# A change to a kernel

A Trainium2 kernel in Tile. Each change is traced through the code before it is run; then its result is given, and at the end why.

## The inputs

From the reference program:

~~~python
kernel_name = 'mk_sandwich_d1_jaxref_r4_e9ebc0'
_drawn_inputs = setup_inputs
def setup_inputs(seed: int=0):
    np.random.seed(seed)
    _w = jnp.asarray
    def _L0_attn_setup():
        import jax, jax.numpy as jnp
        import numpy as np
        B, S, HIDDEN = (2, 512, 1024)
        TP = 2
        PART = HIDDEN // TP
        NUM_HEADS = 16 // TP
        HEAD_DIM = PART // NUM_HEADS
        MASKED_BIAS = -10000.0
        key = jax.random.key(seed)
        k_x, k_wq, k_bq, k_wo, k_bo = jax.random.split(key, 5)
        x = jax.random.normal(k_x, (B, S, HIDDEN), dtype=jnp.float32)
        w_qkv = jax.random.normal(k_wq, (3 * PART, HIDDEN), dtype=jnp.float32) * 0.02
        b_qkv = jax.random.normal(k_bq, (3 * PART,), dtype=jnp.float32) * 0.02
        w_o = jax.random.normal(k_wo, (HIDDEN, PART), dtype=jnp.float32) * 0.02
        b_o = jax.random.normal(k_bo, (HIDDEN,), dtype=jnp.float32) * 0.02
        return {'x': x, 'w_qkv': w_qkv, 'b_qkv': b_qkv, 'w_o': w_o, 'b_o': b_o}
    _L0_attn_in = _L0_attn_setup()
    def _L0_ffn_setup():
        import jax, jax.numpy as jnp
        import numpy as np
        RANKS = (8, 16, 32, 64)
        TOPK = 1
        SCALING = 1.0 / 4
        key = jax.random.key(seed)
        ks = jax.random.split(key, 7)
        D_IN, D_OUT, MAX_R, N_RANKS = (1024, 1024, 64, len(RANKS))
        B_, S_ = (4, 512)
        return {'hidden_states': jax.random.normal(ks[0], (B_, S_, D_IN), jnp.float32), 'W': jax.random.normal(ks[1], (D_OUT, D_IN), jnp.float32) * 0.02, 'b': jax.random.normal(ks[2], (D_OUT,), jnp.float32) * 0.02, 'A': jax.random.normal(ks[3], (MAX_R, D_IN), jnp.float32) * 0.02, 'B': jnp.zeros((D_OUT, MAX_R), jnp.float32) + jax.random.normal(ks[4], (D_OUT, MAX_R), jnp.float32) * 0.02, 'gate_w': jax.random.normal(ks[5], (N_RANKS, D_IN), jnp.float32) * 0.02, 'gate_b': jax.random.normal(ks[6], (N_RANKS,), jnp.float32) * 0.02}
    _L0_ffn_in = _L0_ffn_setup()
    _d = {'L0_attn_x': _L0_attn_in['x'], 'L0_attn_w_qkv': _L0_attn_in['w_qkv'], 'L0_attn_b_qkv': _L0_attn_in['b_qkv'], 'L0_attn_w_o': _L0_attn_in['w_o'], 'L0_attn_b_o': _L0_attn_in['b_o'], 'L0_ffn_W': _L0_ffn_in['W'], 'L0_ffn_b': _L0_ffn_in['b'], 'L0_ffn_A': _L0_ffn_in['A'], 'L0_ffn_B': _L0_ffn_in['B'], 'L0_ffn_gate_w': _L0_ffn_in['gate_w'], 'L0_ffn_gate_b': _L0_ffn_in['gate_b']}
    _x0 = _d['L0_attn_x']
    _d['L0_attn_x'] = jax.random.normal(jax.random.fold_in(jax.random.key(seed), 1), (8, 512, 1024), dtype=_x0.dtype)
    del _x0
    return _d
def setup_inputs(seed=0):
    import zlib
    import numpy as np
    out = dict(_drawn_inputs(seed))
    spreads = {}
    factors = {'L0_ffn_b': 3.238, 'L0_ffn_gate_b': 22.242}
    for name, (base, spread) in spreads.items():
        noise = np.random.default_rng([zlib.crc32(name.encode()), seed]).standard_normal(out[name].shape)
        drawn = base * np.exp(spread * noise) if base else spread * noise
        out[name] = jnp.asarray(drawn.astype(out[name].dtype))
    for name, factor in factors.items():
        out[name] = (out[name] * factor).astype(out[name].dtype)
    return out
~~~

## The kernel

This version passes the check below.

~~~python
from contextlib import ExitStack
import concourse.bass as bass
import concourse.tile as tile
from concourse import mybir, bass_isa
from concourse._compat import with_exitstack
F32 = mybir.dt.float32
F16 = mybir.dt.float16
I32 = mybir.dt.int32
AF = mybir.ActivationFunctionType
ALU = mybir.AluOpType
AX = mybir.AxisListType
PSUM = bass.MemoryType.PSUM
DRAM = bass.MemoryType.DRAM
EPS = 1e-5
BIG = 1e30
TINY = 2.0 ** -20
@with_exitstack
def kernel_body(
    ctx: ExitStack,
    tc: tile.TileContext,
    x: bass.AP,
    wqkv: bass.AP,
    bqkv: bass.AP,
    wo: bass.AP,
    bo: bass.AP,
    wf: bass.AP,
    bf: bass.AP,
    ag: bass.AP,
    bl: bass.AP,
    gb: bass.AP,
    jinv: bass.AP,
    rinv: bass.AP,
    out: bass.AP,
):
    nc = tc.nc
    P = 128
    NB, S, D = x.shape
    NT = S // P
    KC = D // P
    NP = 4
    R = 64
    G = 4
    cp = ctx.enter_context(tc.tile_pool(name="const", bufs=1))
    wp = ctx.enter_context(tc.tile_pool(name="wts", bufs=1))
    fp = ctx.enter_context(tc.tile_pool(name="f4", bufs=1))
    hp = ctx.enter_context(tc.tile_pool(name="half", bufs=1))
    sp = ctx.enter_context(tc.tile_pool(name="small", bufs=4))
    dp = ctx.enter_context(tc.tile_pool(name="dram", bufs=1, space=DRAM))
    pmm = ctx.enter_context(tc.tile_pool(name="pmm", bufs=3, space=PSUM))
    ps2 = ctx.enter_context(tc.tile_pool(name="ps2", bufs=2, space=PSUM))
    pav = ctx.enter_context(tc.tile_pool(name="pav", bufs=1, space=PSUM))
    uid = [0]
    def T(pool, shape, dt, tag, bufs=None):
        uid[0] += 1
        kw = {} if bufs is None else {"bufs": bufs}
        return pool.tile(shape, dt, tag=tag, name=f"{tag}_{uid[0]}", **kw)
    cols = cp.tile([P, 192], F32, tag="cols", name="cols")
    ncol = [0]
    def C(shape, dt, name):
        if len(shape) == 2 and shape[1] <= 12:
            ncol[0] += shape[1]
            assert ncol[0] <= 192
            return cols[:, ncol[0] - shape[1] : ncol[0]]
        return cp.tile(shape, dt, tag=name, name=name)
    def small(w, tag):
        return T(sp, [P, w], F32, tag)
    S_STEP, AV_LAG = 20, 64
    V, A, G_, PE, SY = nc.vector, nc.scalar, nc.gpsimd, nc.tensor, nc.sync
    mask = C([P, S], F32, "mask")
    G_.memset(mask, 0.0)
    G_.affine_select(
        out=mask[:, S - P :], in_=mask[:, S - P :], pattern=[[-1, P]],
        compare_op=ALU.is_ge, fill=-BIG, base=0, channel_multiplier=1,
    )
    bq_raw = C([P, 12], F32, "bq_raw")
    SY.dma_start(out=bq_raw, in_=bqkv)
    bq_abs = C([P, 12], F32, "bq_abs")
    V.tensor_scalar(bq_abs, bq_raw, -1.0, None, ALU.mult)
    V.tensor_tensor(bq_abs, bq_abs, bq_raw, ALU.max)
    V.tensor_scalar(bq_abs, bq_abs, 2.0 ** -10, None, ALU.mult)
    mhalf = C([P, 1], F32, "mhalf")
    G_.memset(mhalf, -0.5)
    def pow2(m, pref):
        n = m.shape[1]
        r = C([P, n], F32, pref + "_r")
        G_.partition_all_reduce(r, m, P, bass_isa.ReduceOp.max)
        V.tensor_scalar(r, r, TINY, None, ALU.max)
        p = C([P, n], F32, pref + "_p")
        V.tensor_scalar(p.bitcast(I32), r.bitcast(I32), 0x7F800000, None, ALU.bitwise_and)
        i = C([P, n], F32, pref + "_i")
        V.tensor_scalar(i.bitcast(I32), p.bitcast(I32), -1, 254 << 23, ALU.mult, ALU.add)
        return p, i
    def absmax(dst, src):
        V.tensor_reduce(dst, src, AX.X, ALU.max, apply_absolute_value=True)
    def split(dst_hi, dst_lo, src, scale):
        A.activation(dst_hi, src, AF.Copy, scale=scale)
        V.scalar_tensor_tensor(dst_lo, src, scale, dst_hi, ALU.mult, ALU.subtract)
    w = {}
    def new_weights():
        w["A"] = T(wp, [P, 2, KC, S], F16, "wA")
        w["B"] = T(wp, [P, 2, 4, KC, P], F16, "wB")
        w["C"] = T(wp, [P, 2, 4, KC, P], F16, "wC")
    new_weights()
    w["O"] = T(wp, [P, 2, NP, D], F16, "wO")
    bq = C([P, 8], F32, "bq")
    esc = C([P, NP], F32, "esc")
    nesc = C([P, NP], F32, "nesc")
    bv = C([P, NP], F32, "bv")
    qk_p, qk_s, vs = {}, {}, {}
    def load_x(b, t):
        xt = T(fp, [P, D], F32, "f4", 4)
        SY.dma_start(out=xt, in_=x[b, t * P : (t + 1) * P, :])
        return xt
    def load_chunk(c):
        st = T(fp, [P, KC, P], F32, "f4", 4)
        SY.dma_start(out=st, in_=wqkv[c])
        return st
    def chunk_max(dst, st, c):
        absmax(dst, st.rearrange("p a b -> p (a b)"))
        V.tensor_tensor(dst, dst, bq_abs[:, c : c + 1], ALU.max)
    def split_qk(c, st):
        pair, isk = c % 4, c // 4
        wt = w["B"] if pair < 2 else w["C"]
        n = (pair % 2) * 2 + isk
        split(wt[:, 0, n], wt[:, 1, n], st, qk_s[c])
    def split_v(j, st):
        split(
            w["A"][:, 0, :, j * P : (j + 1) * P], w["A"][:, 1, :, j * P : (j + 1) * P], st, vs["s"]
        )
    def prep_qk(c):
        pair, isk = c % 4, c // 4
        st = load_chunk(c)
        m = C([P, 1], F32, f"m_{c}")
        chunk_max(m, st, c)
        p, i = pow2(m, f"w{c}")
        qk_s[c] = C([P, 1], F32, f"sw_{c}")
        V.tensor_scalar(qk_s[c], i, 4.0, None, ALU.mult)
        V.tensor_scalar(bq[:, c : c + 1], bq_raw[:, c : c + 1], i, 8.0, ALU.mult, ALU.mult)
        split_qk(c, st)
        qk_p[c] = p
        if isk:
            V.tensor_scalar(esc[:, pair : pair + 1], p, qk_p[pair], 1.0 / 64, ALU.mult, ALU.mult)
            V.tensor_scalar(nesc[:, pair : pair + 1], esc[:, pair : pair + 1], -1.0, None, ALU.mult)
    def prep_v():
        m4 = C([P, 4], F32, "m_v4")
        sts = []
        for j in range(4):
            st = load_chunk(8 + j)
            chunk_max(m4[:, j : j + 1], st, 8 + j)
            sts.append(st)
        m = C([P, 1], F32, "m_v")
        V.tensor_reduce(m, m4, AX.X, ALU.max)
        p, i = pow2(m, "wv")
        vs["i"] = i
        vs["s"] = C([P, 1], F32, "sw_v")
        V.tensor_scalar(vs["s"], i, 4.0, None, ALU.mult)
        V.tensor_scalar(bv, bq_raw[:, 8:12], i, 8.0, ALU.mult, ALU.mult)
        for j in range(4):
            split_v(j, sts[j])
    def reload_weights():
        new_weights()
        for c in range(8):
            split_qk(c, load_chunk(c))
        for j in range(4):
            split_v(j, load_chunk(8 + j))
    bo_s = C([P, D], F32, "bo_s")
    eps_a = C([P, 1], F32, "eps_a")
    def prep_o():
        m4 = C([P, 4], F32, "m_o4")
        for j in range(4):
            st = T(fp, [P, D], F32, "f4", 4)
            SY.dma_start(out=st, in_=wo[j])
            absmax(m4[:, j : j + 1], st)
        m = C([P, 1], F32, "m_o")
        V.tensor_reduce(m, m4, AX.X, ALU.max)
        p, i = pow2(m, "wo")
        sc = C([P, 1], F32, "sw_o")
        V.tensor_scalar(sc, i, 2.0 ** 13, None, ALU.mult)
        for j in range(4):
            st = T(fp, [P, D], F32, "f4", 4)
            SY.dma_start(out=st, in_=wo[j])
            split(w["O"][:, 0, j, :], w["O"][:, 1, j, :], st, sc)
        sa = C([P, 1], F32, "sa")
        V.tensor_scalar(sa, sc, vs["i"], 8.0, ALU.mult, ALU.mult)
        SY.dma_start(out=bo_s, in_=bo.partition_broadcast(P))
        V.tensor_scalar(bo_s, bo_s, sa, None, ALU.mult)
        V.tensor_scalar(eps_a, sa, sa, EPS, ALU.mult, ALU.mult)
    def ln_stats(halves, eps, mul):
        st6 = T(sp, [P, 2, 6], F32, "st6")
        for k, h in enumerate(halves):
            V.bn_stats(st6[:, k, :], h)
        mv = small(2, "mv")
        V.bn_aggr(mv, st6)
        v = small(1, "lnv")
        if isinstance(eps, float):
            G_.tensor_scalar(v, mv[:, 1:2], eps, None, ALU.add)
        else:
            G_.tensor_tensor(v, mv[:, 1:2], eps, ALU.add)
        y = small(1, "lny")
        G_.tensor_tensor(y, v, mhalf, ALU.pow)
        t = small(1, "lnt")
        G_.tensor_tensor(t, y, y, ALU.mult)
        G_.tensor_tensor(t, t, v, ALU.mult)
        G_.tensor_scalar(t, t, -0.5 * mul, 1.5 * mul, ALU.mult, ALU.add)
        rstd = small(1, "rstd")
        G_.tensor_tensor(rstd, y, t, ALU.mult)
        return mv[:, 0:1], rstd
    def ln_split_T(xt, XT, t, mul):
        mean, rstd = ln_stats((xt[:, : D // 2], xt[:, D // 2 :]), EPS, mul)
        V.tensor_scalar(xt, xt, mean, rstd, ALU.subtract, ALU.mult)
        hl = T(hp, [P, 2, D], F16, "hl", 2)
        A.copy(hl[:, 0, :], xt)
        G_.tensor_tensor(hl[:, 1, :], xt, hl[:, 0, :], ALU.subtract)
        for s in range(2):
            SY.dma_start_transpose(out=XT[:, s, :, t * P : (t + 1) * P], in_=hl[:, s, :])
    def new_XT():
        return T(hp, [P, 2, KC, S], F16, "XT", 2)
    x1 = [[T(dp, [P, D], F32, f"x1_{b}_{t}") for t in range(NT)] for b in range(NB)]
    PASSES = ((0, 0), (0, 1), (1, 0))
    def mm(ps, lhsT, rhs, start, stop):
        tc.keep_in_program_order(PE.matmul(ps, lhsT=lhsT, rhs=rhs, start=start, stop=stop))
    def mm3(ps, lhs, rhs, n):
        for k in range(n):
            for j, (a, b) in enumerate(PASSES):
                mm(ps, lhs(a, k), rhs(b, k), k == 0 and j == 0, k == n - 1 and j == 2)
                yield
    def v_block(st, t):
        XT = st["XT"]
        ps = T(pmm, [P, S], F32, "mm")
        yield from mm3(
            ps, lambda a, k: XT[:, a, k, t * P : (t + 1) * P], lambda b, k: w["A"][:, b, k, :], KC
        )
        vt = T(hp, [P, 2, S], F16, "v", 6)
        A.copy(vt[:, 0, :], ps)
        V.tensor_tensor(vt[:, 1, :], ps, vt[:, 0, :], ALU.subtract)
        st["v"][t] = vt
    def qk_chunk(st, c):
        pair, isk = c % 4, c // 4
        XT = st["XT"]
        wt = w["B"] if pair < 2 else w["C"]
        n = (pair % 2) * 2 + isk
        ps = T(pmm, [P, S], F32, "mm")
        yield from mm3(ps, lambda a, k: wt[:, a, n, k, :], lambda b, k: XT[:, b, k, :], KC)
        o = T(hp, [P, 2, S], F16, "qk", 6)
        A.activation(o[:, 0, :], ps, AF.Identity, bias=bq[:, c : c + 1])
        V.scalar_tensor_tensor(o[:, 1, :], ps, bq[:, c : c + 1], o[:, 0, :], ALU.add, ALU.subtract)
        st["qk"][c] = o
    def softmax_block(st, pair, i, full=None):
        q, k = st["qk"][pair], st["qk"][4 + pair]
        n = NT if full else i + 1
        L = n * P
        s = T(ps2, [P, 2, S], F32, "s")
        for j, (a, b) in enumerate(PASSES):
            for h in range(2):
                r = slice(h * 64, h * 64 + 64)
                mm(s[:, h, :L], q[r, a, i * P : (i + 1) * P], k[r, b, :L], j == 0, j == 2)
        rmax = small(2, "rmax")
        nb = st["nb"][:, pair, i, :]
        rsum = small(2, "rsum")
        rr = small(2, "rr")
        pe = []
        for h in range(2):
            e = T(fp, [P, S], F32, "e", 4)
            if full:
                keep, drop, fill = full
                c0 = S - P - i * P
                V.tensor_tensor(e, s[:, h, :], keep[:, c0 : c0 + S], ALU.mult)
                V.scalar_tensor_tensor(
                    e, drop[:, c0 : c0 + S], fill[:, pair : pair + 1], e, ALU.mult, ALU.add
                )
                V.tensor_reduce(rmax[:, h : h + 1], e, AX.X, ALU.max)
            else:
                V.tensor_tensor_reduce(
                    out=e[:, :L], in0=s[:, h, :L], in1=mask[:, S - L :], scale=1.0, scalar=-3e38,
                    op0=ALU.add, op1=ALU.max, accum_out=rmax[:, h : h + 1],
                )
            pe.append(e)
        V.tensor_scalar(nb, rmax, nesc[:, pair : pair + 1], None, ALU.mult)
        for h in range(2):
            A.activation(
                pe[h][:, :L], pe[h][:, :L], AF.Exp, bias=nb[:, h : h + 1],
                scale=esc[:, pair : pair + 1], accum_out=rsum[:, h : h + 1],
            )
        V.reciprocal(rr, rsum)
        V.tensor_scalar(rr, rr, 1024.0, None, ALU.mult)
        hl = T(hp, [P, NT, 2, 2, P], F16, "phl", 2)
        for h in range(2):
            e3 = pe[h][:, :L].rearrange("p (j f) -> p j f", f=P)
            A.activation(hl[:, :n, h, 0, :], e3, AF.Copy, scale=rr[:, h : h + 1])
            V.scalar_tensor_tensor(
                hl[:, :n, h, 1, :], e3, rr[:, h : h + 1], hl[:, :n, h, 0, :],
                ALU.mult, ALU.subtract,
            )
        PT = T(hp, [P, NT, 2, 2, P], F16, "PT", 4)
        SY.dma_start_transpose(
            out=PT[:, :n].rearrange("p j h s t -> p (j h s) t"),
            in_=hl[:, :n].rearrange("p j h s f -> p (j h s f)"),
        )
        st["PT"][pair, i] = PT
    def av_block(st, pair, i, full=None):
        n = NT if full else i + 1
        if i == 0:
            st["av"] = T(pav, [P, S], F32, "av")
        av, PT = st["av"], st["PT"].pop((pair, i))
        for j in range(n):
            for m, (a, b) in enumerate(PASSES):
                for h in range(2):
                    c0 = pair * P + h * 64
                    mm(
                        av[h * 64 : h * 64 + 64, i * P : (i + 1) * P],
                        st["v"][j][:, a, c0 : c0 + 64], PT[:, j, h, b, :],
                        j == 0 and m == 0, j == n - 1 and m == 2,
                    )
        if i == NT - 1:
            v32 = T(fp, [P, S], F32, "v32", 1)
            A.activation(v32, av, AF.Identity, bias=bv[:, pair : pair + 1], scale=2.0 ** -10)
            VT = T(hp, [P, 2, S], F16, "VT", 6)
            V.tensor_copy(VT[:, 0, :], v32)
            G_.tensor_tensor(VT[:, 1, :], v32, VT[:, 0, :], ALU.subtract)
            st["VT"][pair] = VT
    def o_block(st, b, t):
        a32 = T(fp, [P, D], F32, "a32", 2)
        ps = [T(pmm, [P, S], F32, "mm") for _ in range(2)]
        ts = slice(t * P, (t + 1) * P)
        for p in range(NP):
            for j, (pa, pb) in enumerate(PASSES):
                for h in range(2):
                    mm(
                        ps[h], st["VT"][p][:, pa, ts], w["O"][:, pb, p, h * S : (h + 1) * S],
                        p == 0 and j == 0, p == NP - 1 and j == 2,
                    )
                    yield
        for h in range(2):
            V.tensor_tensor(
                a32[:, h * S : (h + 1) * S], ps[h], bo_s[:, h * S : (h + 1) * S], ALU.add
            )
        mean, rstd = ln_stats((a32[:, :S], a32[:, S:]), eps_a, 1.0)
        xr = T(fp, [P, D], F32, "xr", 2)
        SY.dma_start(out=xr, in_=x[b, ts, :])
        V.tensor_scalar(a32, a32, mean, rstd, ALU.subtract, ALU.mult)
        G_.tensor_tensor(a32, a32, xr, ALU.add)
        SY.dma_start(out=x1[b][t], in_=a32)
    def ln1(st, b, t):
        ln_split_T(load_x(b, t), st["XT"], t, 2.0)
    def max_f():
        m8 = C([P, 8], F32, "m_f8")
        mx = C([P, 5], F32, "m_f")
        for j in range(8):
            st = T(fp, [P, D], F32, "f4", 4)
            SY.dma_start(out=st, in_=wf[j // 4, j % 4])
            absmax(m8[:, j : j + 1], st)
        V.tensor_reduce(mx[:, 0:1], m8, AX.X, ALU.max)
        st = T(fp, [P, KC, R + G], F32, "f4", 4)
        SY.dma_start(out=st, in_=ag)
        V.tensor_reduce(mx[:, 1:2], st[:, :, :R], AX.XY, ALU.max, apply_absolute_value=True)
        V.tensor_reduce(mx[:, 2:3], st[:, :, R:], AX.XY, ALU.max, apply_absolute_value=True)
        st = T(fp, [P, D], F32, "f4", 4)
        SY.dma_start(out=st, in_=bl)
        absmax(mx[:, 3:4], st)
        st = T(fp, [P, D], F32, "f4", 4)
        SY.dma_start(out=st, in_=bf.partition_broadcast(P))
        absmax(mx[:, 4:5], st)
        return pow2(mx, "wf")
    f = {}
    def scales_f():
        p, i = max_f()
        sw = C([P, 1], F32, "sw_f")
        u = C([P, 1], F32, "su_f")
        V.tensor_scalar(sw, i[:, 0:1], 2.0 ** 14, None, ALU.mult)
        V.tensor_scalar(u, i[:, 1:2], i[:, 3:4], 2.0 ** 13, ALU.mult, ALU.mult)
        V.tensor_tensor(sw, sw, u, ALU.min)
        V.tensor_scalar(u, i[:, 4:5], 2.0 ** 23, None, ALU.mult)
        V.tensor_tensor(sw, sw, u, ALU.min)
        f["w"] = sw
        f["a"] = C([P, 1], F32, "sa_f")
        V.tensor_scalar(f["a"], i[:, 1:2], 2.0 ** 10, None, ALU.mult)
        f["g"] = C([P, 1], F32, "sg_f")
        V.tensor_scalar(f["g"], i[:, 2:3], 2.0 ** 10, None, ALU.mult)
        f["gi"] = C([P, 1], F32, "sgi_f")
        V.tensor_scalar(f["gi"], p[:, 2:3], 2.0 ** -15, None, ALU.mult)
        f["b"] = C([P, 1], F32, "sb_f")
        V.tensor_scalar(f["b"], p[:, 1:2], sw, 2.0, ALU.mult, ALU.mult)
        f["bias"] = C([P, 1], F32, "sbias_f")
        V.tensor_scalar(f["bias"], sw, 2.0 ** -9, None, ALU.mult)
        sf = C([P, 1], F32, "sf_f")
        V.tensor_scalar(sf, sw, 32.0, None, ALU.mult)
        f["eps"] = C([P, 1], F32, "eps_f")
        V.tensor_scalar(f["eps"], sf, sf, EPS, ALU.mult, ALU.mult)
        f["gb"] = C([P, NT, G], F32, "gb_f")
        for t in range(NT):
            SY.dma_start(out=f["gb"][:, t, :], in_=gb.partition_broadcast(P))
        f["jinv"] = C([P, R], F32, "jinv_f")
        SY.dma_start(out=f["jinv"], in_=jinv.partition_broadcast(P))
        f["rinv"] = C([P, G], F32, "rinv_f")
        SY.dma_start(out=f["rinv"], in_=rinv.partition_broadcast(P))
    ONE = 2.0 ** 14
    def prep_fx():
        n = KC * (R + G)
        AG = C([P, 2, KC, R + G], F16, "AG")
        B1 = C([P, D], F16, "B1")
        B2 = C([P, D], F16, "B2")
        st = T(fp, [P, KC, R + G], F32, "f4", 4)
        SY.dma_start(out=st, in_=ag)
        split(AG[:, 0, :, :R], AG[:, 1, :, :R], st[:, :, :R], f["a"])
        split(AG[:, 0, :, R:], AG[:, 1, :, R:], st[:, :, R:], f["g"])
        st = T(fp, [P, D], F32, "f4", 4)
        SY.dma_start(out=st, in_=bl)
        A.activation(B1, st, AF.Copy, scale=f["b"])
        G_.memset(B2, 0.0)
        V.scalar_tensor_tensor(B2[:R], st[:R], f["b"][:R], B1[:R], ALU.mult, ALU.subtract)
        st = T(fp, [P, D], F32, "f4", 4)
        SY.dma_start(out=st[64:65, :], in_=bf)
        SY.dma_start(out=st[96:97, :], in_=bf)
        bh = T(hp, [P, D], F16, "hl", 2)
        A.activation(B2[64:65, :], st[64:65, :], AF.Copy, scale=f["bias"][64:65])
        A.activation(bh[96:97, :], st[96:97, :], AF.Copy, scale=f["bias"][96:97])
        V.scalar_tensor_tensor(
            B2[96:97, :], st[96:97, :], f["bias"][96:97], bh[96:97, :], ALU.mult, ALU.subtract
        )
        f.update(AG=AG, B1=B1, B2=B2)
    def prep_f(h):
        wt = T(wp, [P, 2, KC, S], F16, "wA" if h == 0 else "wB")
        for j in range(4):
            st = T(fp, [P, 2, S], F32, "f4", 4)
            SY.dma_start(out=st, in_=wf[h, j].rearrange("p (a o) -> p a o", a=2))
            split(wt[:, 0, 2 * j : 2 * j + 2, :], wt[:, 1, 2 * j : 2 * j + 2, :], st, f["w"])
        f["W", h] = wt
    def ln2(st, b, t):
        xt = T(fp, [P, D], F32, "f4", 4)
        SY.dma_start(out=xt, in_=x1[b][t])
        ln_split_T(xt, st["XT"], t, 32.0)
    def route(st):
        XT = st["XT"]
        ps = T(pav, [P, NT, R + G], F32, "av")
        for t in range(NT):
            for _ in mm3(
                ps[:, t, :], lambda a, k: XT[:, a, k, t * P : (t + 1) * P],
                lambda b, k: f["AG"][:, b, k, :], KC,
            ):
                pass
        g = T(sp, [P, NT, G], F32, "g")
        V.scalar_tensor_tensor(g, ps[:, :, R:], f["gi"], f["gb"], ALU.mult, ALU.add)
        mx = small(NT, "gmx")
        V.tensor_reduce(mx, g, AX.X, ALU.max)
        V.tensor_tensor(g, g, mx.unsqueeze(2).to_broadcast([P, NT, G]), ALU.is_ge)
        V.tensor_tensor(g, g, f["rinv"].unsqueeze(1).to_broadcast([P, NT, G]), ALU.mult)
        iv = small(NT, "giv")
        V.tensor_reduce(iv, g, AX.X, ALU.max)
        xa = T(fp, [P, NT, R], F32, "e", 4)
        V.tensor_tensor(
            xa, f["jinv"].unsqueeze(1).to_broadcast([P, NT, R]),
            iv.unsqueeze(2).to_broadcast([P, NT, R]), ALU.is_gt,
        )
        V.scalar_tensor_tensor(xa, ps[:, :, :R], 2.0 ** -11, xa, ALU.mult, ALU.mult)
        xh = T(hp, [P, 2, NT, P], F16, "phl", 2)
        A.copy(xh[:, 0, :, :R], xa)
        V.tensor_tensor(xh[:, 0, :, R:], xa, xh[:, 0, :, :R], ALU.subtract)
        A.copy(xh[:, 1, :, :R], xa)
        G_.memset(xh[:, 1, :, R:], 0.0)
        G_.memset(xh[:, 1, :, 64:65], ONE)
        G_.memset(xh[:, 1, :, 96:97], ONE)
        XA = T(hp, [P, 2, NT, P], F16, "qk", 6)
        SY.dma_start_transpose(
            out=XA.rearrange("p s t c -> p (s t) c"), in_=xh.rearrange("p s t c -> p (s t c)")
        )
        st["XA"] = XA
    def f_block(st, b, t):
        XT, XA = st["XT"], st["XA"]
        y = T(ps2, [P, 2, S], F32, "s")
        ts = slice(t * P, (t + 1) * P)
        for k in range(KC):
            for j, (pa, pb) in enumerate(PASSES):
                for h in range(2):
                    mm(y[:, h, :], XT[:, pa, k, ts], f["W", h][:, pb, k, :], k == 0 and j == 0, False)
                    yield
        for s, bm in enumerate((f["B1"], f["B2"])):
            for h in range(2):
                mm(y[:, h, :], XA[:, s, t, :], bm[:, h * S : (h + 1) * S], False, s == 1)
                yield
        mean, rstd = ln_stats((y[:, 0, :], y[:, 1, :]), f["eps"], 1.0)
        nmr = small(1, "nmr")
        V.tensor_scalar(nmr, mean, rstd, -1.0, ALU.mult, ALU.mult)
        xr = T(fp, [P, D], F32, "xr", 2)
        SY.dma_start(out=xr, in_=x1[b][t])
        o = T(fp, [P, D], F32, "a32", 2)
        for h in range(2):
            A.activation(o[:, h * S : (h + 1) * S], y[:, h, :], AF.Identity, bias=nmr, scale=rstd)
        G_.tensor_tensor(o, o, xr, ALU.add)
        SY.dma_start(out=out[b, ts, :], in_=o)
    def new_state():
        return dict(XT=new_XT(), v={}, qk={}, PT={}, VT={})
    GRP = 24
    fillers = []
    clock = [0]
    start = {}
    inserts = []
    def add(key, n, gen):
        start[key] = clock[0]
        fillers.append((clock[0], gen))
        clock[0] += n
    def at(time, fn):
        inserts.append((time, len(inserts), fn))
    sa, sf = {}, {}
    def begin_a(b):
        sa[b] = new_state()
        sa[b]["nb"] = nb_all[:, b]
    def begin_f(b):
        sf[b] = dict(XT=new_XT())
    nb_all = C([P, NB, NP, NT, 2], F32, "nb_all")
    def gv(b, t):
        return lambda: v_block(sa[b], t)
    def gq(b, c):
        return lambda: qk_chunk(sa[b], c)
    def go(b, t):
        return lambda: o_block(sa[b], b, t)
    def gf(b, t):
        return lambda: f_block(sf[b], b, t)
    for b in range(NB):
        def qk(p):
            add(("q", b, p), GRP, gq(b, p))
            add(("k", b, p), GRP, gq(b, 4 + p))
        def vv(*ts):
            for t in ts:
                add(("v", b, t), GRP, gv(b, t))
        def oo(*ts):
            for t in ts:
                if b > 0:
                    add(("o", b - 1, t), GRP, go(b - 1, t))
        qk(0); vv(0, 1); qk(1); vv(2, 3); qk(2); oo(0, 1); qk(3); oo(2, 3)
    ffn = [(b, t) for b in range(NB) for t in range(NT)]
    for b, t in ffn[:2]:
        add(("f", b, t), 52, gf(b, t))
    for t in range(NT):
        add(("o", NB - 1, t), GRP, go(NB - 1, t))
    for b, t in ffn[2:]:
        add(("f", b, t), 52, gf(b, t))
    ts_, tav = -100, -100
    for b in range(NB):
        for p in range(NP):
            for i in range(NT):
                ts_ = max(ts_ + S_STEP, start["k", b, p] + GRP + 8)
                at(ts_, lambda b=b, p=p, i=i: softmax_block(sa[b], p, i))
                tav = max(tav + 8, ts_ + AV_LAG, start["v", b, i] + GRP + 8)
                at(tav, lambda b=b, p=p, i=i: av_block(sa[b], p, i))
    for b in range(1, NB):
        t0 = start["q", b - 1, 0]
        n = start["q", b, 0] - t0
        at(t0 + n // 8, lambda b=b: begin_a(b))
        for t in range(NT):
            at(t0 + n // 8 + t * n // 5, lambda b=b, t=t: ln1(sa[b], b, t))
    t0 = start["v", NB - 1, 3] - 24
    at(t0, lambda: begin_f(0))
    for t in range(NT):
        at(t0 + 30 * t, lambda t=t: ln2(sf[0], 0, t))
    t0 = start["v", NB - 1, 3] + GRP
    at(t0, lambda: prep_f(0))
    at(t0 + 24, lambda: prep_f(1))
    at(start["f", 0, 0] - 1, lambda: route(sf[0]))
    for b in range(1, NB):
        t0 = start["f", b - 1, 0] if b > 1 else start["f", 0, 2] - 60
        at(t0, lambda b=b: begin_f(b))
        for t in range(NT):
            at(t0 + 1 + 40 * t, lambda b=b, t=t: ln2(sf[b], b, t))
        at(start["f", b - 1, 3] + 26, lambda b=b: route(sf[b]))
    t0 = start["q", min(1, NB - 1), 0]
    at(t0, prep_o)
    at(t0 + 100, scales_f)
    at(t0 + 200, prep_fx)
    begin_a(0)
    prep_qk(0)
    for t in range(NT):
        ln1(sa[0], 0, t)
    prep_qk(4)
    prep_v()
    for c in (1, 5, 2, 6, 3, 7):
        prep_qk(c)
    inserts.sort(key=lambda z: z[:2])
    pos = 0
    for t0, gen in fillers:
        now = t0
        while pos < len(inserts) and inserts[pos][0] <= now:
            inserts[pos][2]()
            pos += 1
        for _ in gen():
            now += 1
            while pos < len(inserts) and inserts[pos][0] <= now:
                inserts[pos][2]()
                pos += 1
    assert pos == len(inserts)
def kernel(
    L0_attn_x, L0_attn_w_qkv, L0_attn_b_qkv, L0_attn_w_o, L0_attn_b_o, L0_ffn_W, L0_ffn_b,
    L0_ffn_A, L0_ffn_B, L0_ffn_gate_w, L0_ffn_gate_b,
):
    import numpy as _np
    import concourse.bacc as _bacc
    import concourse.tile as _tile
    from concourse import mybir as _mybir
    from concourse.bass_utils import run_bass_kernel_spmd as _run
    c = _np.ascontiguousarray
    x = c(L0_attn_x)
    nb, s, d = x.shape
    f32 = x.dtype
    lay = {
        "x": x,
        "wqkv": c(L0_attn_w_qkv.reshape(12, 128, 8, 128).transpose(0, 3, 2, 1)),
        "bqkv": c(L0_attn_b_qkv.reshape(12, 128).transpose(1, 0)),
        "wo": c(L0_attn_w_o.transpose(1, 0).reshape(4, 128, d)),
        "bo": c(L0_attn_b_o.reshape(1, d)),
        "wf": c(
            L0_ffn_W.reshape(2, 512, 4, 2, 128).transpose(0, 2, 4, 3, 1).reshape(2, 4, 128, d)
        ),
        "bf": c(L0_ffn_b.reshape(1, d)),
        "ag": c(
            _np.concatenate([L0_ffn_A, L0_ffn_gate_w], 0).reshape(68, 8, 128).transpose(2, 1, 0)
        ),
        "bl": c(_np.concatenate([L0_ffn_B.transpose(1, 0)] * 2, 0)),
        "gb": c(L0_ffn_gate_b.reshape(1, 4)),
        "jinv": (1.0 / (_np.arange(64) + 0.5)).astype(f32).reshape(1, 64),
        "rinv": (1.0 / _np.array([8, 16, 32, 64])).astype(f32).reshape(1, 4),
    }
    nc = _bacc.Bacc("TRN2", target_bir_lowering=False, num_devices=1, dynamic_dma_scratch_size=1024)
    arrays, args = {}, []
    for name, a in lay.items():
        arrays[f"in_{name}_dram"] = a
        args.append(
            nc.dram_tensor(
                f"in_{name}_dram", a.shape, _mybir.dt.from_np(a.dtype), kind="ExternalInput"
            ).ap()
        )
    args.append(
        nc.dram_tensor("out_0_dram", (nb, s, d), _mybir.dt.from_np(f32), kind="ExternalOutput").ap()
    )
    with _tile.TileContext(nc) as tc:
        kernel_body(tc, *args)
    r = _run(nc, [arrays], core_ids=[0])
    return r.results[0]["out_0_dram"]
~~~

## The check

Each version is built for the chip and then run in the instruction-level simulator with its race detector on. The run must end, and the outputs must be finite and agree with the reference within bounds. A version can fail by a data race, a semaphore race, a deadlock, NaN or inf, wrong values, a read of memory that it has not written, or a refusal by the build. The simulator fills memory that was never written with NaN and refuses most reads of bytes that still belong to an earlier tile. Tile gives a tile its slot at its first write; tiles of one tag take their slots in the order in which the code first writes them, while other ready work may be reordered; a deadlock over slots is found when the kernel is built.

## Change 1, to the kernel above

~~~diff
--- before.py
+++ after.py
@@ -538,7 +538,7 @@
     for b in range(NB):
         for p in range(NP):
             for i in range(NT):
-                ts_ = max(ts_ + S_STEP, start["k", b, p] + GRP + 8)
+                ts_ = max(ts_ + S_STEP, start["k", b, p] + GRP + 24)
                 at(ts_, lambda b=b, p=p, i=i: softmax_block(sa[b], p, i))
                 tav = max(tav + 8, ts_ + AV_LAG, start["v", b, i] + GRP + 8)
                 at(tav, lambda b=b, p=p, i=i: av_block(sa[b], p, i))
~~~

### Trace

1. One hunk. The earliest insert time of `softmax_block(sa[b], p, i)` moves from `start["k", b, p] + GRP + 8` to `+ GRP + 24`. `tav` follows through `ts_ + AV_LAG`. No operand, shape or pool size changes. Only the trace order moves, against tags `qk` (6), `v` (6), `VT` (6), `PT` (4), `av` (1), `mm` (3) and the dictionaries in `st`.

2. Filler clock. Every attention filler takes `GRP` = 24.
- b=0 has no `oo`: k0=24, k1=120, k2=216, k3=264, batch 1 starts at 288.
- b≥1, offsets from T: q0 0, k0 24, v0 48, v1 72, q1 96, k1 120, v2 144, v3 168, q2 192, k2 216, o0 240, o1 264, q3 288, k3 312, o2 336, o3 360, length 384. T_b = 288+384(b−1).

3. `ts_` by hand, b=0, new floor k+48.
- p0: 72, 92, 112, 132. p1: floor 168, 168..228. p2: floor 264, 264..324. p3: floor 312, but 324+20=344, so 344..404 (old 328..388).
- b=1: p0 floor 360, chain 424..484; p1 floor 456, chain 504..564; p2 floor 552, chain 584..644; p3 floor 648, chain 664..724.
- b=2, T=672, offsets: p0 72..132, p1 168..228, p2 264..324, p3 360..420.
- b=3: p0 chain 420−384+20=56, floor 72 wins. Batches 2 to 7 share these offsets (old: 16 lower).

4. `tav`, steady state, is `ts_`+64 or v_i+32 (80, 104, 176, 200): p0 136, 156, 176, 200; p1 232..292; p2 328..388; p3 424..484, which is T_next+40..100. Batch 0 p3 ends at 468 = T1+180, batch 1 at 788 = T2+116.

5. Is `st["VT"][3]` set before `o_block` reads it? For b<7, o0 starts at T_next+240, later than 180, 116 and 100. For b=7, E = T7+384; `ffn[:2]` takes 104, so `("o", 7, 0)` starts at E+104. The last `av_block` is at E+100, inside filler ("f",0,1), which spans E+52..104 with 48+4=52 yields. It is traced 4 ticks before; no missing key. All inserts precede the end, so `assert pos == len(inserts)` holds.

6. Tag `qk`, 6 slots. A chunk's tile is allocated after its matmuls, at start+24, and released after its pair's last softmax.
- b=0: q0, k0 free at 132; q1, k1 at 228. Writes: q2 216, k2 240, q3 264, k3 288, so q2, k2, q3, k3 are live. Next q0' 312, k0' 336 make 6; pair 2 was released at 324, so 4 remain at 336. q1' at 408 finds pair 3 released at 404; k1' 432 makes 4.
- b=1, absolute: q2' 504 (pair 0 free at 484) 3, k2' 528 4, q3' 600 (pair 1 free 564) 3, k3' 624 4, q0'' 696 (pair 2 free 644) 3, k0'' 720 4.
The peak is 5, at 312. `XA` from `route(sf[0])` at E−1 joins q3 and k3 only.

7. Tag `v`, 6 slots. Tile v_j's last reader is p3's `av_block` i=3, for all four j. The next batch writes v0' at T+72, v1' at T+96 (6 live), v2' at T+168. For batch 0, T1+168 = 456, and the last `av_block` is at 468. Old value: 388+64 = 452, before 456. The order has flipped.

8. Does that form a cycle? `mm` applies `tc.keep_in_program_order` to every matmul. Order on PE: v2' matmuls 432–456 into an `mm` slot, then `A.copy(vt[:, 0, :], ps)` waits for a `v` slot, freed by the `av_block` at 468. Before 468 PE holds v3' matmuls (456 on), needing another `mm` slot, and the softmax at 464, using `s`. With `bufs=3`: q1' (384–408), k1' (408–432), v2', v3'. q1' is evacuated into a `qk` slot that step 6 shows free, so v3' gets a slot. PE reaches 468.

9. What feeds that `av_block`? `PT` from the softmax at 404, traced well before the blocked copy. Live `PT` at 468: 404, 424, 444, 464, four, since 384's was consumed at 448. `PT` 464 is not needed by it. The `av` tile was taken at 408. The softmax at 464 needs an `s` slot of two; 424's `s` is freed by vector reads traced earlier. So the `av_block` depends on nothing behind the waiting copy, and the slot is given at first write, with other ready work free to reorder.

10. Remaining places. `VT`: batch 0's four are read by o until T1+384; next writes at 548, 628 make 6; the third at 708 follows release at 672. `route` at E−1 takes `av` between p2's end (offset 388?) Correcting: E−1 is offset 383, while p2's `av` spans 328..388 (old 312..372). The `av` tag has one slot; `route`'s matmuls at 383 wait for its release, which needs the `av_block` i=3 matmuls at 388 and the `v32` read. Those matmuls stand behind `route`'s in forced PE order.

11. Weighing: step 7's wait resolves, but step 10 is a cycle on every schedule: `route` waits for the `av` slot, and the slot's release waits for matmuls ordered after `route`. A deadlock over slots should be found at build.

Verdict before the run: it deadlocks (chance of passing: 3 in 100).

### Result

The version deadlocked.

~~~text
DeadlockException: Deadlock detected!
Tile f4_2100_11588 (needed by I-11589, InstDMACopy from kernel.py::430) is waiting for a slot of tag 'f4' of pool 'f4' (bufs=4); all of that tag's slots are held by f4_2012_11091, f4_2040_11204, f4_2056_11290, f4_2074_11378.
Tile av_1943_10584 (needed by I-10585, InstMatmult from kernel.py::221) is waiting for a slot of tag 'av' of pool 'pav' (bufs=1); all of that tag's slots are held by av_1912_10409.
Tile xr_1996_11018 (needed by I-11019, InstDMACopy from kernel.py::484) is waiting for a slot of tag 'xr' of pool 'f4' (bufs=2); all of that tag's slots are held by xr_1956_10719, xr_1984_10882.
If the tiles on a line above must be live at the same time, raise bufs= for their tag or give some of them another tag.
  line 633, in kernel: with _tile.TileContext(nc) as tc:
~~~

## Trying a fix

Step 10 found it: `av_1943_10584` is `route`'s tile, traced at E−1, and `av_1912_10409` is pair 2's, whose last matmuls come at offset 388. A repair must trace those before offset 383; shortening `AV_LAG` does so while keeping the later softmax floor.

~~~diff
--- before.py
+++ after.py
@@ -65,5 +65,5 @@
     def small(w, tag):
         return T(sp, [P, w], F32, tag)
-    S_STEP, AV_LAG = 20, 64
+    S_STEP, AV_LAG = 20, 48
     V, A, G_, PE, SY = nc.vector, nc.scalar, nc.gpsimd, nc.tensor, nc.sync
     mask = C([P, S], F32, "mask")
~~~

Every `ts_` is 16 later than in the passing kernel, so a lag of 48 gives every `tav` its old value: pair 2's last `av_block` returns to offset 372, before `route` at 383, and pair 3 starts at 408. The remaining risk is softmax at 380, 400 and 420 around `route` and the first `f_block`, which share `e`, `phl` and `s`. Their slots are freed by work traced earlier, and fewer `PT` tiles are live, so passing is likely. Chance of passing: 90 in 100.

The patched version passed the check.

The run confirms that an earlier `av_block` frees the slot for `route`; the patched version was not run on a chip. It cures the fault and keeps the later softmax floor, but leaves 16 ticks fewer than in the first kernel between each softmax and its `av_block`, whose times no longer follow the change. "A repair must trace those before offset 383" is too strong: by the printed times, `route` could also be inserted between 292 and 328.

## Why change 1 failed

Every matmul passes through `tc.keep_in_program_order`, and `route` shares tag `av` of pool `pav`, `bufs=1`, with the pairs. By the code and the message, `route` must not be traced between a pair's first and last `av_block`. Before the change, `GRP + 8` ended pair 2 at 372 and started pair 3 at 408, so 383 fell in the gap. The `f4` and `xr` waits likely follow from the stalled matmuls.

On a chip. The build stops while the instructions are being ordered, so no program exists and nothing reaches a chip.

The trace in hindsight. Step 10 decided it, and its spans, 328..388 and the old 312..372, hold when recounted. Steps 8, 10 and 11 took `keep_in_program_order` to force the order of matmuls from its name, since its body is not printed; the reported `InstMatmult` waiting on `av` agrees. The `v` slot wait raised in step 7 (write at 456, last reader at 468) and cleared in steps 8 and 9 is absent from the message. The patched version does not test that closure: its last reader is back at 404 + 48 = 452, before the write.

To carry over. When a change shifts insert times in a kernel whose matmuls are kept in program order, recompute for each tile the span from its first write to the last such matmul that its release needs. Check that no other tile of the tag is first written by a matmul inside the spans of as many tiles as the tag has slots (here one), above all where two phases meet.
